# A change to a kernel

A Trainium2 kernel in raw Bass. Each change is traced through the code before it is run; then its result is given, and at the end why.

## The inputs

From the reference program:

~~~python
kernel_name = 'mk_adaln_d2_jaxref_r8_508d01'
~~~

The reference program's inputs, by name, type and shape:

~~~text
L0_attn_x: float32 [32, 256, 128]
L0_attn_Wq: float32 [128, 128]
L0_attn_bq: float32 [128]
L0_attn_Wk: float32 [128, 128]
L0_attn_bk: float32 [128]
L0_attn_Wv: float32 [128, 128]
L0_attn_bv: float32 [128]
L0_attn_Wo: float32 [128, 128]
L0_attn_bo: float32 [128]
L0_attn_slopes: float32 [16]
L0_ffn_router_weight: float32 [128, 16]
L0_ffn_gate_up_proj: float32 [16, 128, 128]
L0_ffn_gate_up_proj_bias: float32 [16, 128]
L0_ffn_down_proj: float32 [16, 64, 128]
L0_ffn_down_proj_bias: float32 [16, 128]
L0_c: float32 [32, 128]
L0_wmod: float32 [128, 768]
L1_attn_W_query: float32 [16, 128, 8]
L1_attn_W_key: float32 [16, 128, 8]
L1_attn_W_val: float32 [16, 128, 8]
L1_attn_W_out: float32 [16, 8, 128]
L1_ffn_router_w: float32 [16, 128]
L1_ffn_Wg: float32 [16, 128, 64]
L1_ffn_Wu: float32 [16, 128, 64]
L1_ffn_Wd: float32 [16, 64, 128]
L1_ffn_Sg: float32 [128, 256]
L1_ffn_Su: float32 [128, 256]
L1_ffn_Sd: float32 [256, 128]
L1_ffn_shared_gate_w: float32 [128, 1]
L1_c: float32 [32, 128]
L1_wmod: float32 [128, 768]
~~~

## The kernel

This version passes the check below. Parts that the changes do not touch are left out, as marked.

~~~python
from contextlib import ExitStack
import numpy as np
import concourse.bass as bass
from concourse import mybir
F32 = mybir.dt.float32
BF16 = mybir.dt.bfloat16
U32 = mybir.dt.uint32
I32 = mybir.dt.int32
ALU = mybir.AluOpType
ACT = mybir.ActivationFunctionType
AX_X = mybir.AxisListType.X
P = 128
B = 32
S = 256
TT = S // P
D = 128
H = 16
DH = D // H
E = 16
# ... lines 20 to 26 left out
UNITS = 2 * B
SCALE = float(DH) ** -0.5
# ... lines 29 to 35 stand in the diff
UNIT_AT = [sum(SIZES[:g]) for g in range(NG + 1)]
BLOCKS = [size * S * 2 // P + E for size in SIZES]
NB = max(BLOCKS)
# ... lines 39 to 48 stand in the diff
    def __init__(self, no):
        self.no = no
        self.layer = 0 if no < B else 1
        self.par = no % 2
        self.tri = no % 3
        self.batch = no - B * self.layer
        self.group = max(g for g in range(NG) if UNIT_AT[g] <= no)
        self.slot = no - UNIT_AT[self.group]
        self.last = no + 1 == UNIT_AT[self.group + 1]
    def count(self, per, c):
        return self.no * per + c
    def count1(self, per, c):
        return (self.no - B) * per + c
    def has(self, back):
        return self.no >= back
class Quad:
    def __init__(self, no):
        self.no = no
        self.group = max(g for g in range(NG) if PIECE_AT[g] <= no)
        self.i = no - PIECE_AT[self.group]
        self.layer = 0 if self.group < SECOND else 1
        self.tail = self.group >= TAIL
        first = PIECE_AT[TAIL]
        self.par = no % 2
        self.lane = (no - first) % LANES if self.tail else 0
        self.nth = (no - first) // LANES
        start = self.tail and self.nth == 0
        self.before = first - 1 if start else no - LANES if self.tail else no - 1
        self.before_bank = first - 2 + min(self.lane, 1) if start else no - LANES if self.tail else no - 2
        self.blk = self.bank = self.lane if self.tail else self.par
    def count1(self, c):
        return self.no - PIECE_AT[SECOND] + c
def at(step, after):
    n, k = divmod(step - after, H)
    return Unit(n) if k == 0 and 0 <= n < UNITS else None
def head_at(step, after):
    n, k = divmod(step - after, H)
    return (Unit(n), k) if 0 <= n < UNITS else (None, None)
END = (UNITS - 1) * H
# ... lines 88 to 104 stand in the diff
assert len(QUAD) == PIECE_AT[NG] and len(SCATTER) == len(GATHER) == 4 * UNITS and len(COMBINE) == UNITS
STEPS = max(COMBINE) + 8
STAGE = {"blocks": (0, 0), "gate_up": (3, 3), "clip": (3, 3), "tanh": (5, 3), "act": (6, 3), "product": (7, 7), "act_t": (10, 6),
         "down": (15, 9), "store": (16, 10), "load": (-12, -5)}
def quad_at(step, stage):
    for tail, after in enumerate(STAGE[stage]):
        q = Quad(QUAD[step - after]) if step - after in QUAD else None
        if q and q.tail == tail:
            return q
def done_at(step, after):
    return Unit(COMBINE[step - after]) if step - after in COMBINE else None
JOBS = {0: [("av0", 32, 0)], 1: [("sh1", 81, 0)], 2: [("o_t1", 50, 0)], 4: [("av1", 36, 0)],
        5: [("h_t", -27, 0), ("ctx_t", 53, S)], 6: [("max_t1", 22, 0), ("h2_t", 70, S)],
        7: [("rank", 87, 0), ("owner", 103, P), ("sh_dn", 87, S)], 8: [("av2", 40, 0)], 9: [("qk", -23, 0)],
        10: [("wo", 58, 0), ("router", 74, S)], 11: [("sh0", 75, 0)], 12: [("av3", 44, 0)],
# ... lines 120 to 123 left out
def build(nc, io, out):
    with ExitStack() as ctx:
        def sb(name, shape, dt=F32):
            return ctx.enter_context(nc.sbuf_tensor(name, shape, dt))
        def sem(name):
            return ctx.enter_context(nc.semaphore(name))
# ... lines 130 to 169 left out
        slopes = sb("slopes", [H, 1])
        ln_st = [sb(f"ln_st{i}", [P, TT, 6]) for i in range(2)]
# ... lines 172 to 177 stand in the diff
        qk_rest = sb("qk_rest", [P, 2 * S])
        qk_part = sb("qk_part", [P, 3, 2 * S], BF16)
        q_stk = [sb(f"q_stk{i}", [P, H // 2, S], BF16) for i in range(3)]
        k_stk = [sb(f"k_stk{i}", [P, H // 2, S], BF16) for i in range(3)]
        v_ext = [sb(f"v_ext{i}", [P, TT, H, VW]) for i in range(2)]
# ... lines 183 to 191 left out
        mod_in = [sb(f"mod_in{i}", [P, 3 * D]) for i in range(2)]
        h2_mid = sb("h2_mid", [P, TT, D])
        h2_row = [sb(f"h2_row{i}", [P, TT, D]) for i in range(10)]
# ... lines 195 to 201 stand in the diff
        sh_gate = sb("sh_gate", [P, TT])
        hot = [sb(f"hot{i}", [P, G, TT, 2, E], BF16) for i in range(2)]
# ... lines 204 to 212 left out
        more, before = (hot_start[:, i * E:(i + 1) * E, :] for i in range(2))
        start_of = sb("start_of", [P, G * TT * 2])
        slot = [sb(f"slot{i}", [P, n * TT * 2], U32) for i, n in enumerate(SIZES)]
# ... lines 216 to 222 left out
        sh_out = sb("sh_out", [P, TT, D])
        gate_s = [sb(f"gate_s{i}", [P, D]) for i in range(2)]
# ... lines 225 to 230 stand in the diff
        h_blk_t = [sb("h_blk_t", [P, QB * P])[:], late[:, 0:512], late[:, 2048:2560]]
        act = [sb("act", [P, QB * P])[:], late[:, 512:1024], late[:, 2560:3072]]
        act_t = [sb("act_t", [P, QB * P])[:], late[:, 1024:1536], late[:, 3072:3584]]
# ... lines 234 to 251 left out
        row_dram = [dram(f"row_dram{l}", (B, 4 * D), F32) for l in range(2)]
# ... lines 253 to 257 left out
        slot_dram = [dram(f"slot_dram{i}", (NB * P, D), F32) for i in range(3)]
        y_dram = [dram(f"y_dram{i}", (NB * P, D), F32) for i in range(3)]
        first_loaded, x_first, rest_loaded, x_rest = sem("first_loaded"), sem("x_first"), sem("rest_loaded"), sem("x_rest")
        pool_const, pool_mask, dve_const = sem("pool_const"), sem("pool_mask"), sem("dve_const")
        c_tanh, c_silu = sem("c_tanh"), sem("c_silu")
        mod_mm, mod_ok = sem("mod_mm"), sem("mod_ok")
        row_ok, row_stored = sem("row_ok"), sem("row_stored")
        bias_ok, bias_stored, bias_back = sem("bias_ok"), sem("bias_stored"), sem("bias_back")
# ... lines 266 to 276 stand in the diff
        stk_loaded = [sem("stk_loaded0"), sem("stk_loaded1")]
        v_ok = sem("v_ok")
# ... lines 279 to 283 left out
        st_mm, exp_done = sem("st_mm"), sem("exp_done")
        av_mm, o_ok = sem("av_mm"), sem("o_ok")
# ... lines 286 to 288 left out
        mod_loaded = [sem("mod_loaded0"), sem("mod_loaded1")]
        h2_step, h2_ok = sem("h2_step"), sem("h2_ok")
        top_step, z_ok, sg_ok, top_tanh = sem("top_step"), sem("z_ok"), sem("sg_ok"), sem("top_tanh")
        w_ok = sem("w_ok")
        hot_ok, hot_summed, two_ok, seen_step = sem("hot_ok"), sem("hot_summed"), sem("two_ok"), sem("seen_step")
# ... lines 294 to 303 left out
        tail_stored = [sem(f"tail_stored{i}") for i in range(LANES)]
        sh_mm, sh_th_ok, sh_glu_ok, sh_act_ok = sem("sh_mm"), sem("sh_th_ok"), sem("sh_glu_ok"), sem("sh_act_ok")
# ... lines 306 to 318 stand in the diff
        def ctx_turn(u):
            return u.no + (AT["ctx_t"] - AT["h_t"]) // H + 1
# ... lines 321 to 330 left out
        def y_freed(q):
            if q.tail and q.nth:
# ... lines 333 to 338 stand in the diff
            sp.dma_start(c_t[0][:], io["c0"]).then_inc(first_loaded, 16)
# ... lines 340 to 343 left out
            for dst, name in ((wq[0], "wq0"), (wk[0], "wk0"), (bq, "bq"), (bk, "bk"), (slopes, "slopes")):
                sp.dma_start(dst[:], io[name]).then_inc(first_loaded, 16)
            sp.dma_start(b_in, io["b_gu"]).then_inc(rest_loaded, 16)
            for dst, name in ((wv[0], "wv0"), (wo[0], "wo0"), (bv, "bv"), (bo, "bo"), (wr[0], "wr0"), (c_t[1], "c1")):
                sp.dma_start(dst[:], io[name]).then_inc(rest_loaded, 16)
            sp.dma_start(wmod[1], io["wmod1"]).then_inc(rest_loaded, 16)
            for dst, name in ((wq[1], "wq1"), (wk[1], "wk1"), (wv[1], "wv1"), (wo[1], "wo1"), (wsgu, "wsgu"), (wsd, "wsd"),
                              (wgu[0], "wgu0"), (wd[0], "wd0"), (wgu[1], "wgu1"), (wd[1], "wd1")):
                sp.dma_start(dst[:], io[name]).then_inc(rest_loaded, 16)
# ... lines 353 to 357 left out
            sp.wait_ge(dve_const, 2)
# ... lines 359 to 394 left out
            def part_rows(u):
# ... lines 396 to 398 left out
                dst = part_dram[u.par]
# ... lines 400 to 430 left out
            def quad_store(q):
# ... lines 432 to 435 left out
                sp.dma_start(y_dram[q.group % 3].rearrange("(j p) d -> p j d", p=P)[:, q.i * QB:(q.i + 1) * QB, :],
                             y_sb[q.lane].rearrange("p (j d) -> p j d", d=D))\
                  .then_inc(tail_stored[q.lane] if q.tail else y_stored[q.group % 2], 16)
            for step in range(FIRST, STEPS):
# ... lines 440 to 456 left out
                q = quad_at(step, "store")
                if q:
                    quad_store(q)
# ... lines 460 to 467 stand in the diff
                if u:
                    if u.has(2):
                        sp.wait_ge(h2_step, u.count(4, -4))
                        sp.wait_ge(att_scaled, u.count(1, -1))
                    sp.dma_start(mod_in[u.par][:], row_dram[u.layer][u.batch:u.batch + 1, 0:3 * D]
                                 .broadcast_to([P, 3 * D])).then_inc(mod_loaded[u.par], 16)
                u = at(step, 76)
                if u and u.layer == 1:
                    if u.no >= B + 2:
# ... lines 477 to 484 stand in the diff
                                 .broadcast_to([P, D])).then_inc(gate_b_in[u.par], 16)
                u = done_at(step, 7)
                if u and u.layer == 1:
                    sp.wait_ge(y_added, u.no + 1)
# ... lines 489 to 492 left out
        def _(pool):
            pool.wait_ge(dve_const, 1)
# ... lines 495 to 506 left out
                               pattern=[[1, E], [-1, E]], channel_multiplier=0).then_inc(pool_const, 1)
# ... lines 508 to 517 stand in the diff
                    pool.wait_ge(rank_dn_mm, u.no)
                    pool.wait_ge(seen_step, u.no - u.group)
                if u.slot == 0:
# ... lines 521 to 527 left out
            def scatter(u, j):
                if j == 0:
                    if u.has(2):
# ... lines 531 to 537 stand in the diff
                    pool.wait_ge(h2_step, u.count(4, 4))
                i = u.slot * 2 * TT + j
                pool.indirect_dma_start(slot_dram[u.group % 3], bass.IndirectOffsetOnAxis(ap=slot[u.group][:, i:i + 1], axis=0),
                                        h2_row[u.no % len(h2_row)][:, j // 2, :], None).then_inc(scattered[u.par], 16)
            def gather(u, j):
                if j == 0:
                    if u.slot == 0:
                        if u.group < TAIL:
                            pool.wait_ge(y_stored[u.group % 2], stored(u.group, PIECES[u.group]))
                        else:
                            for lane in range(LANES):
# ... lines 549 to 562 stand in the diff
                u = at(step, 60)
                if u:
                    pool.wait_ge(att_scaled, u.count(1, 1))
                    pool.tensor_tensor(x[:, u.batch, :, :], x[:, u.batch, :, :], att_tmp[:], ALU.add).then_inc(att_added, 1)
                q = quad_at(step, "product")
                if q and q.layer == 0:
# ... lines 569 to 571 left out
                    pool.tensor_tensor(act[0].rearrange("p (j f) -> p j f", j=QB)[:, :, 0:F],
                                       th_sb[0].rearrange("p (j f) -> p j f", j=QB), u_sb[:], ALU.mult).then_inc(act0_ok, 1)
                u = at(step, -21)
                if u:
                    pool.wait_ge(qk_hi, u.count(1, 1))
                    pool.tensor_tensor(qk_rest[:], qk_f[:], qk_part[:, 0, :], ALU.subtract).then_inc(qk_r, 1)
                u = at(step, -18)
                if u:
                    pool.wait_ge(qk_mid, u.count(1, 1))
                    pool.tensor_tensor(qk_part[:, 2, :], qk_rest[:], qk_part[:, 1, :], ALU.subtract).then_inc(qk_lo, 1)
                u = at(step, 78)
# ... lines 583 to 589 stand in the diff
                                       .broadcast_to([P, TT, D]), ALU.mult).then_inc(y_scaled, 1)
                    pool.wait_ge(y_scaled, u.count(1, 1))
                    pool.tensor_tensor(x[:, u.batch, :, :], x[:, u.batch, :, :], y_two[:], ALU.add).then_inc(y_added, 1)
                u = at(step, 89)
                if u and u.layer == 1:
                    pool.wait_ge(sh_scaled, u.count1(2, 2))
                    pool.tensor_tensor(x[:, u.batch, :, :], x[:, u.batch, :, :], sh_out[:], ALU.add).then_inc(sh_added, 1)
# ... lines 597 to 603 left out
        def _(sc):
            sc.wait_ge(first_loaded, 16 * FIRST_LOADS)
            sc.activation(c_th[0][:], c_t[0][:], ACT.Tanh, scale=0.5).then_inc(c_tanh, 1)
            sc.activation(bq_s[:], bq[:], ACT.Copy, scale=SCALE).then_inc(c_tanh, 1)
            sc.wait_ge(c_tanh, 2)
            sc.wait_ge(mod_ok, 2)
# ... lines 610 to 626 stand in the diff
                    sc.wait_ge(mod_ok, 4)
                if u.has(3):
                    sc.wait_ge(mxt0_v_mm, u.no - 2)
                sc.activation(h_t[u.tri][:], ps_job[BANK["h_t"]][:, 0:S], ACT.Identity,
                              scale=mod[u.layer][:, 1, u.batch:u.batch + 1],
                              bias=mod[u.layer][:, 0, u.batch:u.batch + 1]).then_inc(h_ok, 1)
            def take_o(u, g):
                sc.wait_ge(av_mm, u.count(4, g + 1))
                if g == 0 and u.has(2):
                    sc.wait_ge(ot_mm, u.count(2, -2))
                sc.activation(o_sb[u.par][:, g, :], ps_job[BANK[f"av{g}"]][:, 0:S], ACT.Copy).then_inc(o_ok, 1)
            def take_qk(u):
# ... lines 639 to 642 left out
                if u.layer == 0:
                    sc.activation(qk_f[:, 0:S], b[:, 0:S], ACT.Identity, scale=SCALE, bias=bq_s[:]).then_inc(qk_ok, 1)
                    sc.activation(qk_f[:, S:2 * S], b[:, S:2 * S], ACT.Identity, bias=bk[:]).then_inc(qk_ok, 1)
# ... lines 646 to 655 left out
            def tanh_gate(q):
# ... lines 657 to 661 left out
                else:
                    sc.wait_ge(gu_mm, q.no + 1)
                    gate = ps_lane[q.bank][:].rearrange("p (j g f) -> p j g f", j=QB, g=2)[:, :, 0, :]
                    sc.activation(th_sb[q.lane].rearrange("p (j f) -> p j f", j=QB), gate, ACT.Tanh, scale=0.5).then_inc(th_ok, 1)
            def take_act(q):
# ... lines 667 to 669 left out
                sc.activation(act_t[q.lane], ps_lane[q.bank][:], ACT.Copy).then_inc(at_ok, 1)
            def take_y(q):
# ... lines 672 to 674 left out
                sc.activation(y_sb[q.lane], ps_lane[q.bank][:], ACT.Copy).then_inc(y_ok, 1)
            def tanh_shared(u, c):
# ... lines 677 to 679 left out
                sc.activation(sh_th[:], ps_job[BANK[f"sh{c}"]][:, 0:S], ACT.Tanh, scale=0.5).then_inc(sh_th_ok, 1)
# ... lines 681 to 688 stand in the diff
                    if k >= 8:
                        sc.wait_ge(av_mm, u.count(4, (k - 8) // 4 + 1))
                    elif u.has(1):
                        sc.wait_ge(av_mm, u.count(4, (k + 8) // 4 - 3))
# ... lines 693 to 705 left out
                    take_act(q)
# ... lines 707 to 712 stand in the diff
                u = at(step, AT["qk"])
# ... lines 714 to 716 left out
                if u:
# ... lines 718 to 720 left out
                    sc.activation(qk_part[:, 0, :], qk_f[:], ACT.Copy).then_inc(qk_hi, 1)
                u = at(step, -19)
                if u:
                    sc.wait_ge(qk_r, u.count(1, 1))
                    sc.activation(qk_part[:, 1, :], qk_rest[:], ACT.Copy).then_inc(qk_mid, 1)
# ... lines 726 to 730 left out
                if u:
# ... lines 732 to 736 left out
                    sc.activation(v_ext[u.par][:, :, :, 0:DH],
                                  ps_job[BANK["v"]][:, S:2 * S].rearrange("p (t h d) -> p t h d", t=TT, h=H),
                                  ACT.Copy).then_inc(v_ok, 1)
                u = at(step, AT["ctx_t"])
                if u:
                    sc.wait_ge(h_ctx_mm, ctx_turn(u))
                    if u.has(1):
                        sc.wait_ge(wo_rt_mm, u.no)
                    sc.activation(ctx_t[:], ps_job[BANK["ctx_t"]][:, S:2 * S], ACT.Copy).then_inc(ctx_ok, 1)
                u = at(step, AT["h2_t"])
                if u:
# ... lines 748 to 752 left out
                    sc.activation(h2_t[:], ps_job[BANK["h2_t"]][:, S:2 * S], ACT.Copy).then_inc(h2_ok, 1)
                for c in range(FC):
                    u = at(step, AT[f"sh{c}"])
                    if u and u.layer == 1:
# ... lines 757 to 763 stand in the diff
                        sc.wait_ge(w_ok, u.count(2, 0))
                    if u.no > B:
# ... lines 766 to 771 stand in the diff
                pe.wait_ge(c_silu, 2 * l + 2)
                for i, ch in enumerate((0, 1)):
# ... lines 774 to 779 left out
            def setup():
# ... lines 781 to 789 left out
                pe.wait_ge(dve_const, 5)
            pe.wait_ge(first_loaded, 16 * FIRST_LOADS)
            modulation(0)
            pe.wait_ge(dve_const, 4)
            pe.wait_ge(pool_const, 6)
            def taken(name, u):
                return {"h_t": (h_ok, u.no + 1), "max_t0": (mxt_ok, u.count(2, 1)), "max_t1": (mxt_ok, u.count(2, 2)),
# ... lines 797 to 799 left out
                        "rank": (plan_step, u.group * PLAN + 1) if u.last else (rank_step, u.count(2, 1)),
# ... lines 801 to 807 stand in the diff
                    u.last if name == "owner" else u.layer == 1 if name in ("sh0", "sh1", "sh_dn") else True)]
            def free_bank(step):
                for s in range(step - 2, step - 2 * H, -2):
# ... lines 811 to 819 left out
            def quad_transpose(q):
                if q.tail:
                    pe.wait_ge(tail_loaded[q.lane], (q.nth + 1) * 16)
                    if q.lane == 2 and q.nth == 0:
                        pe.wait_ge(max_done, S_DONE)
# ... lines 825 to 883 left out
            def project_qk(u):
                pe.wait_ge(h_ok, u.count(1, 1))
# ... lines 886 to 888 left out
            def project_v(u):
                b = columns("v")
                for t in range(TT):
                    mm = pe.matmul(b[:, t * D:(t + 1) * D], h_t[u.tri][:, t * P:(t + 1) * P], wv[u.layer][:],
# ... lines 893 to 899 stand in the diff
            def transpose_ctx(u):
# ... lines 901 to 915 left out
            def transpose_rows(u):
                pe.wait_ge(h2_step, u.count(4, 4))
# ... lines 918 to 920 left out
            def router(u):
# ... lines 922 to 1056 left out
        def _(dve):
            def fill(stack, value):
                pair = np.array([(value << 16) | value], np.uint32).view(np.float32)[0]
                for r in (32, 96):
                    last = dve.memset(stack[r:r + 32].bitcast(F32), float(pair))
# ... lines 1062 to 1116 left out
            def setup():
# ... lines 1118 to 1131 left out
                dve.memset(b_stack[:], 0.0).then_inc(dve_const, 1)
                dve.memset(sh_out[:], 0.0)
# ... lines 1134 to 1165 stand in the diff
                                             in1=mod_in[u.par][:, 2 * D:3 * D], op0=ALU.mult, op1=ALU.add)\
                       .then_inc(h2_step, 1)
            def max_split(u, half):
                src, part = mx[:, half], mx_part[half]
# ... lines 1170 to 1172 left out
                dve.tensor_copy(part[:, :, 0, :], src).then_inc(mx_split, 1)
                dve.wait_ge(mx_split, u.count(4, 2 * half + 1))
                dve.tensor_tensor(part[:, :, 1, :], src, part[:, :, 0, :], ALU.subtract).then_inc(mx_split, 1)
            def normalise(u, t):
# ... lines 1177 to 1180 left out
                if t == 0 and u.has(1):
                    dve.wait_ge(h_ctx_mm, ctx_turn(u) - 1)
# ... lines 1183 to 1185 left out
            def top_two(u, part):
                r = ps_job[BANK["router"]][:, S:S + TT * 32].rearrange("p (t e) -> p t e", e=32)
# ... lines 1188 to 1194 stand in the diff
                    if u.layer == 1:
# ... lines 1196 to 1216 stand in the diff
                if u.has(2):
                    sent = Unit(u.no - 2)
                    if not sent.last:
# ... lines 1220 to 1223 left out
            def top_weights(u):
                dve.wait_ge(top_tanh, u.count(1, 1))
                for k, sign in ((0, 0.25), (1, -0.25)):
                    dve.tensor_scalar(w_top[:, u.no, k, :], dz_th[:, 0, :], sign, 0.25, ALU.mult, ALU.add).then_inc(w_ok, 1)
                if u.layer == 1:
                    if u.no > B:
                        dve.wait_ge(sh_scaled, u.count1(2, 0))
                    dve.tensor_scalar(sh_gate[:], dz_th[:, 1, :], 0.25, 0.25, ALU.mult, ALU.add).then_inc(sg_ok, 1)
# ... lines 1232 to 1295 left out
            def quad_act(q):
# ... lines 1297 to 1301 left out
                dve.scalar_tensor_tensor(out=th, in0=th, scalar=1.0, in1=g_sb[:] if q.layer == 0 else gate,
                                         op0=ALU.add, op1=ALU.mult).then_inc(glu_ok, 1)
# ... lines 1304 to 1308 left out
            def shared_act(u, c):
                dve.wait_ge(sh_th_ok, u.count1(FC, c + 1))
                b = ps_job[BANK[f"sh{c}"]]
                dve.scalar_tensor_tensor(out=sh_th[:], in0=sh_th[:], scalar=1.0, in1=b[:, 0:S], op0=ALU.add,
                                         op1=ALU.mult).then_inc(sh_glu_ok, 1)
# ... lines 1314 to 1316 left out
                dve.tensor_tensor(sh_act[:, c, :], sh_th[:], b[:, S:2 * S], ALU.mult).then_inc(sh_act_ok, 1)
            def shared_out(u):
                dve.wait_ge(rank_dn_mm, u.no + 1)
                dve.wait_ge(sg_ok, u.count1(1, 1))
                dve.wait_ge(gate_s_in[u.par], ((u.no - B) // 2 + 1) * 16)
# ... lines 1322 to 1349 stand in the diff
            for step in range(FIRST, STEPS):
# ... lines 1351 to 1375 left out
                if u:
                    dve.wait_ge(wo_rt_mm, u.no + 1)
                    dve.wait_ge(mod_loaded[u.par], (u.no // 2 + 1) * 16)
                    if u.has(1):
                        dve.wait_ge(att_added, u.count(1, 0))
                    dve.tensor_tensor(att_tmp[:], ps_job[BANK["wo"]][:, 0:TT * D].rearrange("p (t d) -> p t d", d=D),
                                      mod_in[u.par][:, 0:D].rearrange("p (o d) -> p o d", o=1).broadcast_to([P, TT, D]),
                                      ALU.mult).then_inc(att_scaled, 1)
# ... lines 1384 to 1387 left out
                for part in range(3):
                    u = at(step, 74 + part // 2)
                    if u:
                        top_two(u, part)
# ... lines 1392 to 1398 stand in the diff
                if u:
                    take_rank(u)
                u = at(step, AT["sh_dn"])
                if u and u.layer == 1:
                    shared_out(u)
                u = at(step, 88)
                if u and u.last:
                    plan(u)
# ... lines 1407 to 1413 stand in the diff
                    if u.no == SPLIT_B:
# ... lines 1415 to 1429 stand in the diff
                    dve.wait_ge(av_mm, 4 * UNITS)
                    for lane in range(1, LANES):
                        dve.memset(act[lane].rearrange("p (j f) -> p j f", j=QB)[:, :, F:P], 0.0).then_inc(lanes_clear, 1)
# ... lines 1433 to 1439 stand in the diff
    from concourse.bass_utils import run_bass_kernel_spmd
# ... lines 1441 to 1474 left out
~~~

## The check

Each version is built for the chip and then run in the instruction-level simulator with its race detector on. The run must end, and the outputs must be finite and agree with the reference within bounds. A version can fail by a data race, a semaphore race, a deadlock, NaN or inf, wrong values, a read of memory that it has not written, or a refusal by the build. The simulator fills memory that was never written with NaN and refuses most reads of bytes that still belong to an earlier tile.

## Change 1, to the kernel above

~~~diff
--- before.py
+++ after.py
@@ -29,7 +29,7 @@
 EPS = 1e-5
 ALPHA, LIMIT = 1.702, 7.0
 VW = 32
-SIZES = [8] * 7 + [4] * 2
+SIZES = [8] * 6 + [6, 6, 4]
 G = max(SIZES)
 NG = len(SIZES)
 QB = 4
@@ -39,10 +39,12 @@
 PIECES = [n // QB for n in BLOCKS]
 PIECE_AT = [sum(PIECES[:g]) for g in range(NG + 1)]
 SECOND = UNIT_AT.index(B)
-TAIL = NG - 3
+TAIL = NG - 2
+LATE = TAIL - 1
+RING = 4
 LANES = 3
 PLAN = 9
-FIRST = -34
+FIRST = -44
 SETUP = -14
 ST_AT = 26
 class Unit:
@@ -88,17 +90,15 @@
 SCATTER, GATHER, QUAD, COMBINE = {}, {}, {}, {}
 for g in range(NG):
     last = (UNIT_AT[g + 1] - 1) * H
-    late = g - TAIL + 1
+    late = g - LATE + 1
     for n in range(2 * TT * SIZES[g]):
-        i, j = n // 4, n % 4
-        SCATTER[last + 91 + 15 * i + 2 * j if late < 0 else
-                END + (-165 + n * 5 // 2, -37 + n * 8 // 5, 27 + n * 8 // 5, 93 + n)[late]] = (UNIT_AT[g] + i, j)
+        SCATTER[last + 92 + n * 3 // 2 if late < 2 else END + (31, 90)[late - 2] + n] = (UNIT_AT[g] + n // 4, n % 4)
     for i in range(PIECES[g]):
-        QUAD[last + 211 + 32 * (i // 3) + (0, 11, 21)[i % 3] if late < 0 else
-             END + (-45 + 8 * i, 58 + 4 * i, 106 + 4 * i, 140 + 4 * i)[late]] = PIECE_AT[g] + i
+        QUAD[last + 147 + 32 * (i // 3) + (0, 11, 21)[i % 3] if late < 0 else
+             END + (-109 + 8 * i, -13 + 7 * i, 58 + 4 * i, 112 + 4 * i)[late]] = PIECE_AT[g] + i
     for i in range(SIZES[g]):
-        first = last + 348 + (H if late < -1 else H // 2) * i if late < 0 else END + (62, 114, 146, 180)[late] + 4 * i
-        apart, lag = (2, 11) if late < 0 else (1, 6)
+        first = last + 286 + 8 * i if late < 0 else END + (-2 + 5 * i, 67 + 4 * i, 107 + 4 * i, 152 + 4 * i)[late]
+        apart, lag = (2, 13) if late < 0 else (1, 9)
         for j in range(2 * TT):
             GATHER[first + apart * j] = (UNIT_AT[g] + i, j)
         COMBINE[first + lag] = UNIT_AT[g] + i
@@ -172,6 +172,8 @@
         ln_mv = [sb(f"ln_mv{i}", [P, TT, 2]) for i in range(2)]
         ln_ve = [sb(f"ln_ve{i}", [P, TT]) for i in range(2)]
         ln_rs = [sb(f"ln_rs{i}", [P, TT]) for i in range(2)]
+        ln_neg = sb("ln_neg", [P, TT])
+        ln_shift = sb("ln_shift", [P, TT])
         xn = sb("xn", [P, TT, D])
         h_t = [sb(f"h_t{i}", [P, S]) for i in range(3)]
         qk_f = sb("qk_f", [P, 2 * S])
@@ -195,7 +197,6 @@
         h2_t = sb("h2_t", [P, S])
         top8 = sb("top8", [P, TT, 8])
         idx8 = sb("idx8", [P, TT, 8], U32)
-        idx_f = sb("idx_f", [P, TT, 2])
         dz = sb("dz", [P, 2, TT])
         dz_th = sb("dz_th", [P, 2, TT])
         w_top = sb("w_top", [P, UNITS, 2, TT])
@@ -225,6 +226,9 @@
         gate_b = [sb(f"gate_b{i}", [P, D]) for i in range(2)]
         y_in = [sb(f"y_in{i}", [P, TT, 2, D]) for i in range(2)]
         y_two = sb("y_two", [P, TT, D])
+        spare = k_stk[0][:].rearrange("p h t -> p (h t)").bitcast(F32).rearrange("p (i t k d) -> p i t k d", i=2, t=TT, k=2)
+        y_rows = [y_in[0][:], y_in[1][:], spare[:, 0], spare[:, 1]]
+        gate_late = [v[:].rearrange("p t h v -> p (t h v)").rearrange("p (u d) -> p u d", d=D) for v in v_ext]
         late = prob[:].rearrange("p a b -> p (a b)")
         stack = [q[:].rearrange("p h t -> p (h t)").bitcast(F32) for q in q_stk]
         h_blk = [sb("h_blk0", [P, QB * D])[:], sb("h_blk1", [P, QB * D])[:], stack[1][:, 0:QB * D]]
@@ -266,11 +270,11 @@
         ali_ok, ali_stored, ali_back = sem("ali_ok"), sem("ali_stored"), sem("ali_back")
         bov_mm, bov_ok, bo_stored, bo_back = sem("bov_mm"), sem("bov_ok"), sem("bo_stored"), sem("bo_back")
         zeros_in = sem("zeros_in")
-        slots_clear = sem("slots_clear")
+        slots_clear = [sem(f"slots_clear{i}") for i in range(3)]
         lanes_clear = sem("lanes_clear")
         ln_done = [sem("ln1_done"), sem("ln2_done")]
         ln_rstd = [sem("ln1_rstd"), sem("ln2_rstd")]
-        h_ctx_mm, h_ok = sem("h_ctx_mm"), sem("h_ok")
+        xn_ok, h_ctx_mm, h_ok = sem("xn_ok"), sem("h_ctx_mm"), sem("h_ok")
         qk_mm, qk_ok = sem("qk_mm"), sem("qk_ok")
         qk_hi, qk_r, qk_mid, qk_lo = sem("qk_hi"), sem("qk_r"), sem("qk_mid"), sem("qk_lo")
         parts_stored = sem("parts_stored")
@@ -306,13 +310,15 @@
         sh_scaled, sh_added = sem("sh_scaled"), sem("sh_added")
         gate_s_in = [sem("gate_s_in0"), sem("gate_s_in1")]
         gate_b_in = [sem("gate_b_in0"), sem("gate_b_in1")]
-        y_gathered = [sem("y_gathered0"), sem("y_gathered1")]
+        y_gathered = [sem(f"y_gathered{i}") for i in range(RING)]
+        gates_in = sem("gates_in")
         y_one, y_summed, y_scaled, y_added = sem("y_one"), sem("y_summed"), sem("y_scaled"), sem("y_added")
         out_stored = sem("out_stored")
         FIRST_LOADS = 7
         REST_LOADS = 20
         ROW_STEPS = 7
         SPLIT_B = 8
+        CLEAR = 6
         S_DONE = UNITS * H
         def h_turn(u):
             return u.no + 1
@@ -333,6 +339,11 @@
                 return tail_stored[q.lane], q.nth * 16
             last = Quad(PIECE_AT[TAIL] - 1 if q.tail else q.no - 1)
             return y_stored[last.group % 2], stored(last.group, last.i + 1)
+        def y_buf(u):
+            if u.group < LATE:
+                return u.par, (u.no // 2 + 1) * 64
+            i, n = u.no % RING, (u.no - UNIT_AT[LATE]) // RING + 1
+            return i, ((UNIT_AT[LATE] // 2 if i < 2 else 0) + n) * 64
         block = ctx.enter_context(nc.Block())
         @block.sync
         def _(sp):
@@ -460,8 +471,8 @@
                 q = quad_at(step, "load")
                 if q and (q.i or q.tail):
                     quad_load(q)
-                if step + 5 in QUAD:
-                    q = Quad(QUAD[step + 5])
+                if step + 6 in QUAD:
+                    q = Quad(QUAD[step + 6])
                     if q.i == 0 and not q.tail:
                         quad_load(q)
                 u = at(step, 44)
@@ -477,8 +488,15 @@
                         sp.wait_ge(sh_scaled, u.count1(2, -2))
                     sp.dma_start(gate_s[u.par][:], row_dram[1][u.batch:u.batch + 1, 3 * D:4 * D]
                                  .broadcast_to([P, D])).then_inc(gate_s_in[u.par], 16)
+                if step == END + 47:
+                    sp.wait_ge(av_mm, 4 * UNITS)
+                    sp.wait_ge(row_stored, 32)
+                    for i, dst in enumerate(gate_late):
+                        first = Unit(UNIT_AT[LATE] + 8 * i).batch
+                        sp.dma_start(dst, row_dram[1][first:first + 8, 3 * D:4 * D].rearrange("(o u) d -> o u d", o=1)
+                                     .broadcast_to([P, 8, D])).then_inc(gates_in, 16)
                 u = done_at(step, -6)
-                if u:
+                if u and u.group < LATE:
                     if u.has(2):
                         sp.wait_ge(y_scaled, u.count(1, -1))
                     sp.dma_start(gate_b[u.par][:], row_dram[u.layer][u.batch:u.batch + 1, 3 * D:4 * D]
@@ -508,10 +526,17 @@
             pool.affine_select(out=tri_b[:], in_=tri_b[:], compare_op=ALU.is_gt, fill=0.0, base=0,
                                pattern=[[1, P]], channel_multiplier=-1).then_inc(pool_const, 1)
             def rstd(u, i):
-                pool.wait_ge(ln_done[i], u.count((6, 4)[i], 4))
+                c = u.count((4, 2)[i], 0)
+                pool.wait_ge(ln_done[i], u.count(4, 4))
+                if i == 0 and u.has(1):
+                    pool.wait_ge(xn_ok, u.count(2, 0))
                 pool.tensor_scalar(ln_ve[i][:], ln_mv[i][:, :, 1], EPS, None, ALU.add).then_inc(ln_rstd[i], 1)
-                pool.wait_ge(ln_rstd[i], u.count(2, 1))
+                pool.wait_ge(ln_rstd[i], c + 1)
                 pool.tensor_tensor(ln_rs[i][:], ln_ve[i][:], neg_half[:], ALU.pow).then_inc(ln_rstd[i], 1)
+                if i == 0:
+                    pool.tensor_scalar(ln_neg[:], ln_mv[0][:, :, 0], -1.0, None, ALU.mult).then_inc(ln_rstd[0], 1)
+                    pool.wait_ge(ln_rstd[0], c + 3)
+                    pool.tensor_tensor(ln_shift[:], ln_neg[:], ln_rs[0][:], ALU.mult).then_inc(ln_rstd[0], 1)
             def count_seen(u):
                 pool.wait_ge(hot_summed, u.no + 1)
                 if u.has(1):
@@ -531,7 +556,7 @@
                         pool.wait_ge(scattered[u.par], u.no // 2 * 64)
                     if u.slot == 0:
                         pool.wait_ge(slot_ok, u.group + 1)
-                        pool.wait_ge(slots_clear, 48)
+                        pool.wait_ge(slots_clear[u.group % 3], CLEAR * 16)
                         if u.group >= 3:
                             for par in range(2):
                                 pool.wait_ge(blk_loaded[par], PIECE_AT[u.group - 2] // 2 * 16)
@@ -549,14 +574,18 @@
                                 pool.wait_ge(tail_stored[lane], (PIECE_AT[u.group + 1] - PIECE_AT[TAIL] + LANES - 1 - lane) // LANES * 16)
                     if u.no < 2:
                         pool.wait_ge(row_stored, 32)
+                    elif u.no < UNIT_AT[LATE] + 2:
+                        pool.wait_ge(y_summed, u.count(2, -2))
+                    elif u.no < UNIT_AT[LATE] + RING:
+                        pool.wait_ge(st_mm, S_DONE)
                     else:
-                        pool.wait_ge(y_summed, u.count(2, -2))
+                        pool.wait_ge(y_summed, u.count(2, 2 - 2 * RING))
                 i = u.slot * 2 * TT + j
-                pool.indirect_dma_start(y_in[u.par][:, j // 2, j % 2, :], None, y_dram[u.group % 3],
+                pool.indirect_dma_start(y_rows[y_buf(u)[0]][:, j // 2, j % 2, :], None, y_dram[u.group % 3],
                                         bass.IndirectOffsetOnAxis(ap=slot[u.group][:, i:i + 1], axis=0))\
-                    .then_inc(y_gathered[u.par], 16)
+                    .then_inc(y_gathered[y_buf(u)[0]], 16)
             for step in range(FIRST, STEPS):
-                for i, after in ((0, -32), (1, 63)):
+                for i, after in ((0, -42), (1, 63)):
                     u = at(step, after)
                     if u:
                         rstd(u, i)
@@ -583,7 +612,7 @@
                 if u:
                     count_seen(u)
                 u = done_at(step, 2)
-                if u and u.group < TAIL - 1:
+                if u and u.group < LATE:
                     pool.wait_ge(y_summed, u.count(2, 2))
                     pool.wait_ge(gate_b_in[u.par], (u.no // 2 + 1) * 16)
                     pool.tensor_tensor(y_two[:], y_two[:], gate_b[u.par][:].rearrange("p (o d) -> p o d", o=1)
@@ -610,17 +639,34 @@
             def setup():
                 sc.wait_ge(rest_loaded, 16 * REST_LOADS)
                 sc.activation(c_th[1][:], c_t[1][:], ACT.Tanh, scale=0.5).then_inc(c_tanh, 1)
-            def clear_slots():
-                sc.wait_ge(dve_const, 6)
-                for i in range(3):
-                    sc.dma_start(slot_dram[i].rearrange("(j p) d -> p j d", p=P),
-                                 sh_out[:, 0:1, :].broadcast_to([P, NB, D])).then_inc(slots_clear, 16)
+            def clear_slots(i, part):
+                if i == 0 and part == 0:
+                    sc.wait_ge(dve_const, 6)
+                n = NB // CLEAR
+                sc.dma_start(slot_dram[i].rearrange("(j p) d -> p j d", p=P)[:, part * n:(part + 1) * n, :],
+                             sh_out[:, 0:1, :].broadcast_to([P, n, D])).then_inc(slots_clear[i], 16)
             def take_max_t(u, half):
                 sc.wait_ge((mxt0_v_mm, mxt1_h2_mm)[half], u.no + 1)
                 if u.has(1):
                     sc.wait_ge(mx_stored[half], u.count(16, 0))
                 sc.activation(mx_t[half][:], ps_job[BANK[f"max_t{half}"]][:].bitcast(BF16)[0:2 * H // 2, 0:S], ACT.Copy)\
                    .then_inc(mxt_ok, 1)
+            def norm_apply(u):
+                sc.wait_ge(ln_rstd[0], u.count(4, 4))
+                if u.has(1):
+                    sc.wait_ge(h_ctx_mm, h_turn(u) - 1)
+                for t in range(TT):
+                    sc.activation(xn[:, t, :], x[:, u.batch, t, :], ACT.Identity, scale=ln_rs[0][:, t:t + 1],
+                                  bias=ln_shift[:, t:t + 1]).then_inc(xn_ok, 1)
+            def first_rows(u):
+                i, gathered = y_buf(u)
+                sc.wait_ge(y_gathered[i], gathered)
+                sc.wait_ge(w_ok, u.count(2, 2))
+                if u.has(1):
+                    sc.wait_ge(y_added, u.no)
+                for t in range(TT):
+                    sc.activation(y_two[:, t, :], y_rows[i][:, t, 0, :], ACT.Copy, scale=w_top[:, u.no, 0, t:t + 1])\
+                      .then_inc(y_one, 1)
             def take_h(u):
                 sc.wait_ge(h_ctx_mm, h_turn(u))
                 if u.no == B:
@@ -681,8 +727,8 @@
             for step in range(FIRST, STEPS):
                 if step == SETUP:
                     setup()
-                if step == 40:
-                    clear_slots()
+                if step in range(40, 40 + 10 * 3 * CLEAR, 10):
+                    clear_slots(*divmod((step - 40) // 10, CLEAR))
                 u, k = head_at(step, ST_AT)
                 if u:
                     sc.wait_ge(st_mm, u.count(16, k + 1))
@@ -707,6 +753,9 @@
                 q = quad_at(step, "down")
                 if q:
                     take_y(q)
+                u = at(step, -33)
+                if u:
+                    norm_apply(u)
                 u = at(step, AT["h_t"])
                 if u:
                     take_h(u)
@@ -757,7 +806,7 @@
                         tanh_shared(u, c)
                 u = at(step, 77)
                 if u:
-                    sc.wait_ge(top_step, u.count(6, 6))
+                    sc.wait_ge(top_step, u.count(5, 5))
                     if u.layer == 1:
                         sc.wait_ge(z_ok, u.count1(1, 1))
                     if u.has(1):
@@ -766,6 +815,9 @@
                         sc.wait_ge(sg_ok, u.count1(1, 0))
                     n = 1 + u.layer
                     sc.activation(dz_th[:, 0:n, :], dz[:, 0:n, :], ACT.Tanh, scale=0.5).then_inc(top_tanh, 1)
+                u = done_at(step, -2)
+                if u:
+                    first_rows(u)
         @block.tensor
         def _(pe):
             def modulation(l):
@@ -801,7 +853,7 @@
                         "v": (v_ok, u.no + 1), "ctx_t": (ctx_ok, u.no + 1), "wo": (att_scaled, u.no + 1),
                         "owner": (column_ok, u.group + 1), "sh0": (sh_act_ok, u.count1(FC, 1)),
                         "sh1": (sh_act_ok, u.count1(FC, 2)), "sh_dn": (sh_scaled, u.count1(2, 2)), "h2_t": (h2_ok, u.no + 1),
-                        "router": (top_step, u.count(6, 4))}[name]
+                        "router": (top_step, u.count(5, 4))}[name]
             def standing(step):
                 units = [(name, at(step, after)) for name, after, _ in JOBS.get(step % H, ())]
                 return [(name, u) for name, u in units if u and (
@@ -893,7 +945,7 @@
                                    start=True, stop=True)
                 return mm
             def transpose_h(u):
-                pe.wait_ge(ln_done[0], u.count(6, 6))
+                pe.wait_ge(xn_ok, u.count(2, 2))
                 for t in range(TT):
                     mm = pe.transpose(columns("h_t")[:, t * P:(t + 1) * P], xn[:, t, :], ident[:])
                 return mm
@@ -1134,32 +1186,26 @@
                 pad = act[0].rearrange("p (j f) -> p j f", j=QB)
                 dve.memset(pad[:, :, F + 1:P], 0.0)
                 dve.memset(pad[:, :, F:F + 1], 2.0).then_inc(dve_const, 1)
-            def norm_stats(u, i, per):
+            def norm_stats(u, i):
                 if u.has(1):
-                    dve.wait_ge(ln_rstd[i], u.count(2, 0))
+                    dve.wait_ge(ln_rstd[i], u.count((4, 2)[i], 0))
                 for t in range(TT):
                     dve.bn_stats(ln_st[i][:, t, :], x[:, u.batch, t, :]).then_inc(ln_done[i], 1)
-                dve.wait_ge(ln_done[i], u.count(per, 2))
+                dve.wait_ge(ln_done[i], u.count(4, 2))
                 for t in range(TT):
                     dve.bn_aggr(ln_mv[i][:, t, :], ln_st[i][:, t, :]).then_inc(ln_done[i], 1)
-            def norm_apply(u):
-                dve.wait_ge(ln_rstd[0], u.count(2, 2))
-                if u.has(1):
-                    dve.wait_ge(h_ctx_mm, h_turn(u) - 1)
-                for t in range(TT):
-                    dve.tensor_scalar(xn[:, t:t + 1, :], x[:, u.batch, t:t + 1, :], ln_mv[0][:, t, 0:1],
-                                      ln_rs[0][:, t:t + 1], ALU.subtract, ALU.mult).then_inc(ln_done[0], 1)
+            def norm_middle(u):
+                dve.wait_ge(ln_rstd[1], u.count(2, 2))
+                dve.wait_ge(mod_loaded[u.par], (u.no // 2 + 1) * 16)
+                for t in range(TT):
+                    dve.scalar_tensor_tensor(out=h2_mid[:, t, :], in0=x[:, u.batch, t, :], scalar=ln_mv[1][:, t, 0:1],
+                                             in1=mod_in[u.par][:, D:2 * D], op0=ALU.subtract, op1=ALU.mult)\
+                       .then_inc(h2_step, 1)
             def norm_rows(u):
                 row = h2_row[u.no % len(h2_row)]
-                dve.wait_ge(ln_rstd[1], u.count(2, 2))
-                dve.wait_ge(mod_loaded[u.par], (u.no // 2 + 1) * 16)
                 if u.no >= len(h2_row):
                     sent = Unit(u.no - len(h2_row))
                     dve.wait_ge(scattered[sent.par], (sent.no // 2 + 1) * 64)
-                for t in range(TT):
-                    dve.scalar_tensor_tensor(out=h2_mid[:, t, :], in0=x[:, u.batch, t, :], scalar=ln_mv[1][:, t, 0:1],
-                                             in1=mod_in[u.par][:, D:2 * D], op0=ALU.subtract, op1=ALU.mult)\
-                       .then_inc(h2_step, 1)
                 for t in range(TT):
                     dve.wait_ge(h2_step, u.count(4, t + 1))
                     dve.scalar_tensor_tensor(out=row[:, t, :], in0=h2_mid[:, t, :], scalar=ln_rs[1][:, t:t + 1],
@@ -1188,7 +1234,7 @@
                 if part == 0:
                     dve.wait_ge(wo_rt_mm, router_turn(u))
                     if u.has(1):
-                        dve.wait_ge(top_step, u.count(6, 0))
+                        dve.wait_ge(top_step, u.count(5, 0))
                     for t in range(TT):
                         dve.max(top8[:, t, :], r[:, t, 0:E]).then_inc(top_step, 1)
                 if part == 1:
@@ -1196,21 +1242,20 @@
                         if u.no > B:
                             dve.wait_ge(top_tanh, u.no)
                         dve.tensor_copy(dz[:, 1, :], r[:, :, E]).then_inc(z_ok, 1)
-                    dve.wait_ge(top_step, u.count(6, 2))
+                    dve.wait_ge(top_step, u.count(5, 2))
+                    if u.has(1):
+                        dve.wait_ge(hot_ok, u.no)
                     for t in range(TT):
                         dve.max_index(idx8[:, t, :], top8[:, t, :], r[:, t, 0:E]).then_inc(top_step, 1)
                 if part == 2:
-                    dve.wait_ge(top_step, u.count(6, 4))
                     if u.has(1):
-                        dve.wait_ge(hot_ok, u.no)
                         dve.wait_ge(top_tanh, u.no)
-                    dve.tensor_copy(idx_f[:], idx8[:, :, 0:2]).then_inc(top_step, 1)
                     dve.tensor_tensor(dz[:, 0, :], top8[:, :, 0], top8[:, :, 1], ALU.subtract).then_inc(top_step, 1)
             def one_hot(u):
-                dve.wait_ge(top_step, u.count(6, 6))
+                dve.wait_ge(top_step, u.count(5, 4))
                 if u.slot == 0 and u.group >= 2:
                     dve.wait_ge(slot_ok, u.group - 1)
-                dve.tensor_tensor(hot[u.group % 2][:, u.slot], idx_f[:].rearrange("p t (k o) -> p t k o", o=1)
+                dve.tensor_tensor(hot[u.group % 2][:, u.slot], idx8[:, :, 0:2].rearrange("p t (k o) -> p t k o", o=1)
                                   .broadcast_to([P, TT, 2, E]), iota_e[:].rearrange("p (a b e) -> p a b e", a=1, b=1)
                                   .broadcast_to([P, TT, 2, E]), ALU.is_equal).then_inc(hot_ok, 1)
                 dve.wait_ge(hot_ok, u.no + 1)
@@ -1322,28 +1367,23 @@
                 if u.no > B:
                     dve.wait_ge(sh_added, u.count1(1, 0))
                 else:
-                    dve.wait_ge(slots_clear, 48)
+                    for cleared in slots_clear:
+                        dve.wait_ge(cleared, CLEAR * 16)
                 for t in range(TT):
                     dve.scalar_tensor_tensor(out=sh_out[:, t, :], in0=ps_job[BANK["sh_dn"]][:, S + t * D:S + (t + 1) * D],
                                              scalar=sh_gate[:, t:t + 1], in1=gate_s[u.par][:], op0=ALU.mult, op1=ALU.mult)\
                        .then_inc(sh_scaled, 1)
             def combine(u):
-                dve.wait_ge(y_gathered[u.par], (u.no // 2 + 1) * 64)
-                dve.wait_ge(w_ok, u.count(2, 2))
-                if u.has(1):
-                    dve.wait_ge(y_added, u.no)
-                for t in range(TT):
-                    dve.tensor_scalar(y_two[:, t, :], y_in[u.par][:, t, 0, :], w_top[:, u.no, 0, t:t + 1], None, ALU.mult)\
-                       .then_inc(y_one, 1)
                 for t in range(TT):
                     dve.wait_ge(y_one, u.count(2, t + 1))
-                    dve.scalar_tensor_tensor(out=y_two[:, t, :], in0=y_in[u.par][:, t, 1, :], scalar=w_top[:, u.no, 1, t:t + 1],
+                    dve.scalar_tensor_tensor(out=y_two[:, t, :], in0=y_rows[y_buf(u)[0]][:, t, 1, :], scalar=w_top[:, u.no, 1, t:t + 1],
                                              in1=y_two[:, t, :], op0=ALU.mult, op1=ALU.add).then_inc(y_summed, 1)
             def add_rows(u):
                 dve.wait_ge(y_summed, u.count(2, 2))
-                dve.wait_ge(gate_b_in[u.par], (u.no // 2 + 1) * 16)
+                dve.wait_ge(gates_in, 32)
                 dve.wait_ge(sh_added, u.count1(1, 1))
-                dve.tensor_tensor(y_two[:], y_two[:], gate_b[u.par][:].rearrange("p (o d) -> p o d", o=1)
+                i, j = divmod(u.no - UNIT_AT[LATE], 8)
+                dve.tensor_tensor(y_two[:], y_two[:], gate_late[i][:, j].rearrange("p (o d) -> p o d", o=1)
                                   .broadcast_to([P, TT, D]), ALU.mult).then_inc(y_scaled, 1)
                 dve.wait_ge(y_scaled, u.count(1, 1))
                 dve.tensor_tensor(x[:, u.batch, :, :], x[:, u.batch, :, :], y_two[:], ALU.add).then_inc(y_added, 1)
@@ -1392,7 +1432,7 @@
                 u = at(step, 76)
                 if u:
                     one_hot(u)
-                u = at(step, 79)
+                u = at(step, 80)
                 if u:
                     top_weights(u)
                 u = at(step, AT["rank"])
@@ -1407,7 +1447,7 @@
                 u = at(step, AT["owner"])
                 if u and u.last:
                     owners(u)
-                u = at(step, -33)
+                u = at(step, -43)
                 if u:
                     if u.no == 0:
                         dve.wait_ge(x_first, 16 * TT)
@@ -1415,15 +1455,15 @@
                         dve.wait_ge(x_rest, 16 * TT)
                     if u.layer == 1:
                         dve.wait_ge(y_added, u.no - B + 1)
-                    norm_stats(u, 0, 6)
-                u = at(step, -30)
-                if u:
-                    norm_apply(u)
+                    norm_stats(u, 0)
                 u = at(step, 62)
                 if u:
                     dve.wait_ge(att_added, u.count(1, 1))
-                    norm_stats(u, 1, 4)
+                    norm_stats(u, 1)
                 u = at(step, 65)
+                if u:
+                    norm_middle(u)
+                u = at(step, 68)
                 if u:
                     norm_rows(u)
                 if step == END + 50:
@@ -1433,7 +1473,7 @@
                 u = done_at(step, 0)
                 if u:
                     combine(u)
-                    if u.group >= TAIL - 1:
+                    if u.group >= LATE:
                         add_rows(u)
 def kernel(**inputs):
     import concourse.bacc as bacc
~~~

### Trace

1. Hunks in diff order.
- `SIZES` becomes [8]*6+[6,6,4]; `TAIL` = 7, `LATE` = 6, `RING` = 4, `FIRST` = -44.
- The SCATTER, QUAD, GATHER and COMBINE schedules are rewritten.
- New `ln_neg` and `ln_shift`; `idx_f` goes. `y_rows` adds two buffers over `k_stk[0]`; `gate_late` lies over `v_ext`.
- Semaphores: `slots_clear` x3, `xn_ok`, `y_gathered` x4, `gates_in`. `y_buf` is new.
- SP: the first block load moves to step+6; gate rows are loaded at END+47.
- Pool: `rstd` gains a shift; gather waits change.
- ScalarE: clears in 18 parts, `norm_apply`, `first_rows`.
- PE: `xn_ok` wait; `top_step` counts go from 6 to 5.
- DVE: `norm_middle` split out, `one_hot` reads `idx8`, `combine` shortened, steps moved.

2. Tables. UNIT_AT = 0,8,16,24,32,40,48,54,60,64. PIECES are 12 six times, then 10, 10, 8; PIECE_AT ends 72, 82, 92, 100. END = 1008. Scatters: group 0 204..250, group 5 844..890, group 6 940..974, group 7 1039..1062, group 8 1098..1113. Quads: group 4 771..888, group 5 899..987, group 6 995..1058, group 7 1066..1102, group 8 1120..1148. Gathers: group 4 910..972, group 5 1006..1044, then 1075..1098, 1115..1138, 1160..1175. No keys collide, so the length assert holds. NB = 48 and CLEAR = 6 give 8 blocks a part.

3. Do loads stay ordered within group 6? Piece 1 sits at 1002 and loads at 990; piece 0 loads at 995-6 = 989. With the old 5 both would fall on one step, the later piece first. The move to 6 settles it.

4. Could `h2_row` (10 deep) stall? Unit 10 reaches `norm_rows` at 228 and needs unit 0's scatters, at 204..208. Generally 128g+208+6s lies below 128g+228+16s. Unit 63 at 1076 needs unit 53, sent by 974. No cycle.

5. Layer 1 input: unit 32's `norm_stats` is at 469 and needs `y_added` 1. Unit 0 combines at 398+13 = 411 and Pool adds at 413. Later groups shift both by 128, so this holds.

6. LayerNorm counts. `ln_done` gets 2 + 2 = 4 per unit, and Pool waits `u.count(4, 4)`. `ln_rstd[0]` gets ve, rs, neg, shift = 4; `c + 3` cannot be met before rs and neg, since shift is not issued yet. ScalarE waits 4u+4; DVE's next `norm_stats` waits 4u. Overwriting `ln_rs[0]` and `ln_shift` waits `xn_ok` at 2u, the previous unit's two activations. `xn` is protected by `h_ctx_mm >= h_turn(u) - 1`. PE reads after `xn_ok` 2u+2. x·rs - mean·rs equals the old formula.

7. `norm_middle` at 65 and `norm_rows` at 68: `h2_step` still gives four increments per unit, and rows wait `u.count(4, t + 1)`. The next unit's middle comes 13 steps after these rows. The mod wait moved ahead with its first reader.

8. Router: max 2, max_index 2, dz 1 make five. `idx8` is overwritten only after `hot_ok >= u.no`, and `one_hot` waits 5u+4, both max_index. Those and dz come from VectorE, which the Trainium skill's TensorE page calls strict FIFO. Is a U32 input with a float iota legal? The Trainium skill's VectorE page says integer operands are converted; values below 16 are exact. PE's `(5, 4)` covers the last router-bank read.

9. Slot clearing: steps 40, 50, .. 210, six per tensor, each adding 16. Group 0's scatter at 204 needs 96 on `slots_clear[0]`, issued by step 90. `sh_out` is first overwritten after all three reach 96.

10. Rings. Units below 48 use `y_in[par]`; unit 46 reaches 24·64. Unit 48: index 0, (24+1)·64. Unit 50: index 2, 64. Unit 63: index 3, 4·64. `k_stk[0]` holds 2048 bf16 = 1024 fp32 = 2·2·2·128. Unit 63 has tri 0 and uses it; unit 50's gather waits `st_mm` 1024, all heads. From unit 52 the wait 2u-6 means unit u-4 summed, which implies its `first_rows` read. `gate_late`: `v_ext` has 2·16·32 = 1024 = 8·128; SP waits `av_mm` 256; batches 16..23 and 24..31; DVE waits 32.

11. `combine` lost its waits on gathers, weights and `y_added`. `first_rows` takes all three before `y_one`, and DVE waits `y_one`, so the order passes through. `first_rows` runs two steps before the combine; in group 5 Pool's previous add lies three before, in late groups DVE's four before. `y_scaled` passes from Pool at unit 47 to DVE at unit 48 through `y_added` 48.

12. Do the lane banks tolerate spacing 7? In group 6 pieces i and i+2 share a bank and are 14 steps apart, while "down" is at 15; group 5's spacing of 8 gives 16. If PE's transpose of i+2 goes into `ps_lane` and waits for `y_ok` of i, in-order PE would block one step before the down that releases it. Likewise lane 1's first tail block at 1070 precedes piece 81's down at 1073. If the bank is first written at gate_up (14+3 = 17), the group is safe; for lane 1 that is step 1073 itself. The bodies of `quad_transpose`, the later quad functions and PE's loop are left out, so neither reading can be fixed; a real deadlock risk remains.

13. Other late dependencies: group 6's last store is 1074 before the gather at 1075; group 7's 1112 before 1115; group 8's 1158 before 1160. SP's tail load at 1061 may wait for the scatter at 1062, but Pool up to there needs the stores by 1003 and otherwise only SP's work before 1061. No cycle.

14. Weighing: every printed count, alias and table entry closes. The riskiest new access is the gather into `k_stk[0]`, closed by `pool.wait_ge(st_mm, S_DONE)`. The one open place is the 14-step bank reuse in group 6, which would be a deadlock and depends on lines left out. The forecast is a pass, with deadlock as the main alternative.

Verdict before the run: it passes the check (chance of passing: 62 in 100).

### Result

The version deadlocked.

~~~text
DeadlockException: Deadlock detected!
simulate(): machine quiescent with 14 timeline(s) still parked — deadlock:
  Core 0: PE waits for ACT, ACT waits for PE.
  Core 0: PE is stuck at I-31337 (Matmult, kernel.py:882): y_ok (Sem201) is 71 and must be >= 72. ACT I-13288 (Activation, kernel.py:721) would add 1, but comes 3 instructions after I-13284, where ACT is stuck; 28 more instructions would add to it.
  Core 0: ACT is stuck at I-13284 (EventSemaphore, just before kernel.py:701): blk_mm (Sem190) is 73 and must be >= 74. PE I-31340 (Matmult, kernel.py:882) would add 1, but comes 3 instructions after I-31337, where PE is stuck; 26 more instructions would add to it.
  Core 0: DVE is stuck at I-41162 (EventSemaphore, just before kernel.py:1421): wo_rt_mm (Sem162) is 59 and must be >= 60. PE I-31377 (Matmult, kernel.py:977) would add 1, but comes 18 instructions after I-31337, where PE is stuck; 5 more instructions would add to it.
  Core 0: PL is stuck at I-5813 (TensorTensor, kernel.py:595): att_scaled (Sem163) is 59 and must be >= 60. DVE
~~~

## Trying a fix

Step 12 found this slip. `y_ok` 71 of 72 is piece 71's output; `blk_mm` 74 is likely piece 73's transpose at 1002, where 71's "down" also falls. Repair: spacing 8, the tail and both gather runs moved behind it, covering lane 1's step-1070 case too.

~~~diff
--- before.py
+++ after.py
@@ -96,7 +96,7 @@
     for i in range(PIECES[g]):
         QUAD[last + 147 + 32 * (i // 3) + (0, 11, 21)[i % 3] if late < 0 else
-             END + (-109 + 8 * i, -13 + 7 * i, 58 + 4 * i, 112 + 4 * i)[late]] = PIECE_AT[g] + i
+             END + (-109 + 8 * i, -13 + 8 * i, 74 + 4 * i, 112 + 4 * i)[late]] = PIECE_AT[g] + i
     for i in range(SIZES[g]):
-        first = last + 286 + 8 * i if late < 0 else END + (-2 + 5 * i, 67 + 4 * i, 107 + 4 * i, 152 + 4 * i)[late]
+        first = last + 286 + 8 * i if late < 0 else END + (-2 + 5 * i, 76 + 4 * i, 123 + 4 * i, 152 + 4 * i)[late]
         apart, lag = (2, 13) if late < 0 else (1, 9)
         for j in range(2 * TT):
~~~

Same-bank pieces are now 16 steps apart, beyond "down" at 15. Group 6 runs 995..1067; tail pieces start at 1082, lane 1 at 1086, after piece 81's down at 1082. Group 7 ends at 1118; same-lane group 8 blocks follow by 10 steps against a down at 9. Gathers start at 1084 and 1131, after stores at 1083 and 1128. Keys stay distinct. A hidden race in left-out lines is the remaining risk. Chance of passing: 82 in 100.

The patched version passed the check.

The run confirms that the cycle is gone; the patched version was not run on a chip. The patch cures the fault, giving up spacing 7 and group 7's start at 1066. Of "the tail", only group 7 moved: `112 + 4 * i` stays. "16 steps apart" is the least for non-tail pairs; tail lanes have 10 or 12. By the bank rule alone, group 7 could start at 1079. "likely piece 73's" guesses at left-out lines. Neither edited line ran alone.

## Why change 1 failed

The deciding rule is in-order issue against a bank's reuse distance, from the code and the message. The Trainium skill's TensorE page keeps MATMULs in program order and makes ScalarE's queue strict FIFO, so a chip would hang too. Before the change, spacing 8 kept bank partners 16 steps apart, and the tail started 15 after the last non-tail quad.

The trace in hindsight. Step 12 raised the right question and left it open, and step 14 then forecast a pass. Step 12 measured only pairs inside groups 5 and 6 and the lane 1 start, so the first collision, quad 71 against 73 across the group boundary, went unvisited. Its escape, "If the bank is first written at gate_up (14+3 = 17), the group is safe", had no printed line behind it. Step 14's "every printed count, alias and table entry closes" was false of quads 71 and 73, and its "one open place" dropped the lane 1 start that step 12 had named.

The printed `self.before_bank = ... else no - 2`, with `"blocks": (0, 0)` and `"down": (15, 9)`, pointed to reuse at the blocks stage. Every older non-tail distance between bank partners exceeded 15, while the new group 6 fell to 14.

The lane 1 case was a likely second fault (1070 before 1073, not reached by the run). Quad 82 at 1066, against quad 80's "down" at 1066, was missed. In the patched version both clear: 1086 after 1082, and 1082 after 1074.

To carry over. When a change respaces a schedule whose blocks reuse a bank, compare each block's step with the finishing step of its bank's previous owner, across group boundaries as well as inside them; where in-order queues hold that finishing work behind the new block's wait, a shortfall, or a tie with the new block taken first, is a deadlock.
